# A change to a kernel

A Trainium2 kernel in Tile. Each change is traced through the code before it is run; then its result is given, and at the end why.

## The inputs

The reference program's inputs, by name, type and shape:

~~~text
x: float32 [4, 512, 256]
ctx_768: float32 [4, 64, 192]
L0_xattn_Wq: float32 [256, 256]
L0_xattn_bq: float32 [256]
L0_xattn_Wk: float32 [192, 256]
L0_xattn_bk: float32 [256]
L0_xattn_Wv: float32 [192, 256]
L0_xattn_bv: float32 [256]
L0_xattn_Wo: float32 [256, 256]
L0_xattn_bo: float32 [256]
L0_xattn_ln_g: float32 [256]
L0_xattn_ln_b: float32 [256]
L0_xattn_W1: float32 [256, 1024]
L0_xattn_b1: float32 [1024]
L0_xattn_W2: float32 [1024, 256]
L0_xattn_b2: float32 [256]
L1_xattn_Wq1: float32 [256, 1024]
L1_xattn_Wk1: float32 [256, 1024]
L1_xattn_Wv1: float32 [256, 1024]
L1_xattn_Wo1: float32 [1024, 256]
L1_xattn_bo1: float32 [256]
L1_xattn_Wq2: float32 [256, 1024]
L1_xattn_Wk2: float32 [192, 1024]
L1_xattn_Wv2: float32 [192, 1024]
L1_xattn_Wo2: float32 [1024, 256]
L1_xattn_bo2: float32 [256]
L1_xattn_Wp: float32 [256, 2048]
L1_xattn_bp: float32 [2048]
L1_xattn_Wf: float32 [1024, 256]
L1_xattn_bf: float32 [256]
L1_xattn_g1: float32 [256]
L1_xattn_b1: float32 [256]
L1_xattn_g2: float32 [256]
L1_xattn_b2: float32 [256]
L1_xattn_g3: float32 [256]
L1_xattn_b3: float32 [256]
L2_xattn_pre_w1: float32 [192, 256]
L2_xattn_pre_w2: float32 [256, 256]
L2_xattn_norm_w: float32 [4, 256]
L2_xattn_in_proj_w: float32 [4, 1024, 256]
L2_xattn_conv_w: float32 [4, 512, 4]
L2_xattn_conv_b: float32 [4, 512]
L2_xattn_x_proj_w: float32 [4, 48, 512]
L2_xattn_dt_proj_w: float32 [4, 512, 16]
L2_xattn_dt_proj_b: float32 [4, 512]
L2_xattn_A_log: float32 [4, 512, 16]
L2_xattn_D_param: float32 [4, 512]
L2_xattn_out_proj_w: float32 [4, 256, 512]
L2_xattn_final_norm_w: float32 [256]
L3_xattn_ln1_g: float32 [256]
L3_xattn_ln1_b: float32 [256]
L3_xattn_ln2_g: float32 [256]
L3_xattn_ln2_b: float32 [256]
L3_xattn_ln3_g: float32 [256]
L3_xattn_ln3_b: float32 [256]
L3_xattn_sa_wq: float32 [256, 256]
L3_xattn_sa_bq: float32 [256]
L3_xattn_sa_wk: float32 [256, 256]
L3_xattn_sa_bk: float32 [256]
L3_xattn_sa_wv: float32 [256, 256]
L3_xattn_sa_bv: float32 [256]
L3_xattn_sa_wo: float32 [256, 256]
L3_xattn_sa_bo: float32 [256]
L3_xattn_ca_wq: float32 [256, 256]
L3_xattn_ca_bq: float32 [256]
L3_xattn_ca_wk: float32 [256, 192]
L3_xattn_ca_bk: float32 [256]
L3_xattn_ca_wv: float32 [256, 192]
L3_xattn_ca_bv: float32 [256]
L3_xattn_ca_wo: float32 [256, 256]
L3_xattn_ca_bo: float32 [256]
L3_xattn_mlp_w1: float32 [1024, 256]
L3_xattn_mlp_b1: float32 [1024]
L3_xattn_mlp_w2: float32 [256, 1024]
L3_xattn_mlp_b2: float32 [256]
~~~

## The kernel

This version passes the check below. Parts that the changes do not touch are left out, as marked.

~~~python
from contextlib import ExitStack
import concourse.bass as bass
import concourse.tile as tile
from concourse import mybir
from concourse.masks import make_identity
from concourse._compat import with_exitstack
F32 = mybir.dt.float32
AF = mybir.ActivationFunctionType
ALU = mybir.AluOpType
AX = mybir.AxisListType
PSUM = bass.MemoryType.PSUM
DRAM = bass.MemoryType.DRAM
P = 128
B = 4
T = 512
NT = B * T // P
TPB = T // P
D = 256
DC = D // P
S = 64
CP = 96
H = 16
FF = 1024
L = 4
E = 512
EC = E // P
# ... lines 27 to 40 left out
_COL = {}
# ... lines 42 to 48 left out
class Pieces:
    def __init__(self):
        self.queues = [[], [], []]
        self.front, self.prep, self.fill = self.queues
        self.norms, self.pend = [], []
        self.side, self.aside, self.busy = None, [], False
    def evict(self, norms=1):
        for ev, ps in self.pend:
            ev(ps)
        self.pend.clear()
        for _ in range(norms):
            if self.norms and next(self.norms[0], 0) == 0:
                self.norms.pop(0)
    def go_on(self, n):
        for _ in range(n):
# ... lines 64 to 66 left out
        self.psum, self.place, self.side = psum, place, side
        return self
    def work_aside(self, n=1):
        for _ in range(min(n, len(self.aside))):
            mm, ev = self.aside.pop(0)
            tag, bufs = self.place
            self.pend.append((ev, mm(self.psum.tile([P, T], F32, name="ps_side", tag=tag, bufs=bufs))))
    def work(self, n=1, fill=1):
        for _ in range(n):
            queues = self.queues if fill else self.queues[:2]
            q = next((q for q in queues if q and (q[0][2] is None or q[0][2]())), None)
            if q is None:
                return
            fill -= q is self.fill
            mm, ev, _ = q.pop(0)
            self.pend.append((ev, mm()))
    def until(self, ok):
        for _ in range(200):
# ... lines 85 to 95 left out
def kernel_body(ctx: ExitStack, tc: tile.TileContext, t: dict, out: bass.AP):
    nc = tc.nc
    keep = ctx.enter_context(tc.tile_pool(name="keep", bufs=1))
# ... lines 99 to 102 left out
    ctxT = keep.tile([CP, 2, B, 2, S], F32, name="ctxT")
# ... lines 104 to 108 left out
    def col(name, i=0, n=1):
        at = _COL[name][0] + i
        return cols[:, at : at + n]
# ... lines 112 to 141 left out
    def matmul_k(dst, pairs):
        n = len(pairs)
        for i, (a, b) in enumerate(pairs):
            nc.tensor.matmul(dst, a, b, start=(i == 0), stop=(i == n - 1))
# ... lines 146 to 155 left out
    def transposed(pool, psum, src, name, g=None, bb=None):
# ... lines 157 to 176 left out
    def cross_kv(pool, psum, Wk, Wv, hd, bk=None, bv=None):
        nch = H * hd // P
        hpc = P // hd
        Kbd = pool.tile([P, nch, B, hpc, S], F32, name="Kbd")
        Vbd = pool.tile([P, B, H // 2, 2, hd], F32, name="Vbd")
        nc.gpsimd.memset(Vbd, 0.0)
        if hd == 64:
            nc.gpsimd.memset(Kbd, 0.0)
        for m in range(nch):
            ps = psum.tile([P, T], F32, name="ps_k", tag="pt")
            matmul_k(
                ps[:, : B * S],
                [(Wk[:, c, m * P : (m + 1) * P], ctxT[:, c, :, 0, :]) for c in range(2)],
            )
            psb = ps[:, : B * S].rearrange("p (b s) -> p b s", b=B)
            if hd == 64:
                for j in range(2):
                    q = slice(j * 64, (j + 1) * 64)
                    nc.vector.tensor_copy(Kbd[q, m, :, j, :], psb[q])
            else:
                kT = pool.tile([P, B, S], F32, name="kT_c", tag="kT_c", bufs=2)
                nc.vector.tensor_scalar(kT, psb, col(bk, m), None, ALU.add)
                nc.vector.tensor_mul(
                    Kbd[:, m],
                    kT.unsqueeze(2).broadcast_to([P, B, hpc, S]),
                    col("mask", 0, 8).unsqueeze(1).unsqueeze(3).broadcast_to([P, B, hpc, S]),
                )
        for b in range(B):
            ps = psum.tile([P, 2, T], F32, name="ps_v", tag="big")
            w = H * hd
            for n0 in range(0, w, T):
                n1 = min(w, n0 + T)
                matmul_k(
                    ps[:, n0 // T, : n1 - n0],
                    [(ctxT[:, c, b].rearrange("p r s -> p (r s)"), Wv[:, c, n0:n1]) for c in range(2)],
                )
            psv = ps.rearrange("p a n -> p (a n)")[:, :w].rearrange("p (h r d) -> p h r d", r=2, d=hd)
            for r in range(2):
                q = slice(r * 64, (r + 1) * 64)
                if bv is None:
                    nc.scalar.copy(Vbd[q, b, :, r, :], psv[q, :, r, :])
                else:
                    bvv = bv.rearrange("p (h r d) -> p h r d", r=2, d=hd)
                    nc.vector.tensor_add(Vbd[q, b, :, r, :], psv[q, :, r, :], bvv[q, :, r, :])
        return Kbd, Vbd
# ... lines 222 to 270 left out
    def prefix_pass(pool, tmp, dram, store, A, far, h63, tail, to):
# ... lines 272 to 316 left out
        for l in range(L):
            more = l < L - 1
# ... lines 319 to 359 left out
            def projected(z, m0):
                def project(ps):
# ... lines 362 to 408 left out
            def sizes(m0):
                def mm(ps):
                    for m in range(m0, m0 + 2):
                        nc.tensor.matmul(
                            ps[:, (m - m0) * PT : (m - m0 + 1) * PT],
                            w_dt[:, m * P : (m + 1) * P],
                            xd[:R, :],
                            start=True,
                            stop=True,
                        )
                def ev(ps):
                    for m in range(m0, m0 + 2):
                        nc.scalar.activation(
                            dt[:, m, :],
                            ps[:, (m - m0) * PT : (m - m0 + 1) * PT],
                            AF.Identity,
                            bias=col("l2_dtb", l * EC + m),
                        )
# ... lines 427 to 465 left out
                    ys[m] = pool.tile([P, 2, PT], F32, name="py", tag="py", bufs=1)
# ... lines 467 to 483 left out
            for i in range(NB + (4 if more else 3)):
# ... lines 485 to 488 left out
                if more and 0 <= i - 2 < NB:
# ... lines 490 to 492 left out
                if more and i > NS // 2 and (i - 3) % (NS // 2) == 0:
# ... lines 494 to 500 left out
            if more:
                for _ in range(3):
                    yield
                yield from by_pe(
# ... lines 505 to 517 left out
    def norm(pool, src, b, xns, bias=None, key=None, tag="xn", lag=1):
        mv = pool.tile([P, TPB, 2], F32, name="ln_mv", tag="ln_mv", bufs=3)
        rstd = pool.tile([P, TPB], F32, name="ln_rstd", tag="ln_rstd", bufs=3)
        for j in range(TPB):
            st = pool.tile([P, 6], F32, name="ln_st", tag="ln_st", bufs=4)
            nc.vector.bn_stats(out=st, in_=src[:, b * TPB + j, :])
            nc.vector.bn_aggr(out=mv[:, j, :], in_=st)
            yield
        nc.vector.tensor_scalar(rstd, mv[:, :, 1], EPS, None, ALU.add)
        nc.gpsimd.tensor_tensor(rstd, rstd, mhalf, ALU.pow)
        for _ in range(lag):
            yield
        xn = src if tag is None else pool.tile([P, TPB, D], F32, name=tag, tag=tag)
        for j in range(TPB):
            i = b * TPB + j
            nc.vector.tensor_scalar(
                xn[:, j, :], src[:, i, :], mv[:, j, 0:1], rstd[:, j : j + 1], ALU.subtract, ALU.mult
            )
            if bias is not None:
                add_bias(src, bias, i)
            if j == TPB - 1:
                xns[b if key is None else key] = xn
            yield
    def features(pool, psum, xns, hTs, b, c, ln, tag="hT"):
        def mm():
            if c == 0:
                hTs[b, 0] = pool.tile([P, DC, T], F32, name=tag, tag=tag)
            ps = psum.tile([P, T], F32, name="ps_tr", tag="pt", bufs=2)
            for j in range(TPB):
                nc.tensor.transpose(ps[:, j * P : (j + 1) * P], xns[b][:, j, c * P : (c + 1) * P], ident)
            return ps
        def ev(ps):
            if ln is None:
                nc.vector.tensor_copy(hTs[b, 0][:, c, :], ps)
            else:
                nc.vector.tensor_scalar(
                    hTs[b, 0][:, c, :], ps, col(ln[0], c), col(ln[1], c), ALU.mult, ALU.add
                )
# ... lines 556 to 567 stand in the diff
                matmul_k(ps, [(Wq[:, k, c * P : (c + 1) * P], hTs[b, 0][:, k, :]) for k in range(DC)])
                return ps
            def ev(ps):
                if c == 0:
                    qTs[b] = [pool.tile([P, DC, T], F32, name="qT", tag="qT", bufs=2), 0]
                nc.vector.tensor_scalar(qTs[b][0][:, c, :], ps, col(bq, c), 0.25, ALU.add, ALU.mult)
                qTs[b][1] = c + 1
            return mm, ev, lambda: (b, 1) in hTs
        def queries(b):
            if ln_q is None:
                xns[b] = X[:, b * TPB : (b + 1) * TPB, :]
            todo.prep.extend(features(pool, psum, xns, hTs, b, c, ln_q) for c in range(DC))
            todo.prep.extend(project(b, c) for c in range(DC))
        def out(g, jj):
            i = 2 * g + jj
            b, j = divmod(i, TPB)
            def mm():
                ps = psum.tile([P, T], F32, name="ps_wo", tag="mi", bufs=3)
                matmul_k(ps[:, :D], [(ATs[g][:, c, jj * P : (jj + 1) * P], Wo[:, c, :]) for c in range(DC)])
                return ps
            def ev(ps):
                if ln_q is None:
                    if j == 0:
                        outs[b] = pool.tile([P, TPB, D], F32, name="out0", tag="out0", bufs=2)
                    o = outs[b][:, j, :]
                    nc.vector.tensor_add(o, ps[:, :D], bias_q)
                    nc.gpsimd.tensor_add(X[:, i, :], X[:, i, :], o)
                    add_bias(X, bias_f, i)
                else:
                    nc.vector.tensor_add(X[:, i, :], ps[:, :D], X[:, i, :])
                at["wo"] = i + 1
                if j == TPB - 1:
                    if ln_q is None:
                        xb, n0 = outs[b], 0
                        todo.norms.append(norm(pool, xb, 0, xf, key=b, tag=None))
                    else:
                        todo.norms.append(norm(pool, X, b, xf, bias_f, tag="xf"))
                    todo.prep.extend(features(pool, psum, xf, hF, b, c, ln_f, "hF") for c in range(DC))
            return mm, ev, lambda: g in ATs
        def half(b):
            todo.until(lambda: (b, 1) in hF and at["ff"] == b)
            if g_tiles is None:
                g = pool.tile([P, FF // P, T], F32, name="gT", tag="gT")
                gTs[b] = [g[:, f, :] for f in range(FF // P)]
            else:
                gTs[b] = [g.rearrange("p c (f t) -> p (c f) t", t=T)[:, f, :] for g in g_tiles for f in range(4)]
            for f in range(FF // P):
                ps = psum.tile([P, T], F32, name="ps_f", tag="mi", bufs=3)
                matmul_k(ps, [(W1[:, c, f * P : (f + 1) * P], hF[b, 0][:, c, :]) for c in range(DC)])
                nc.scalar.activation(gTs[b][f], ps, AF.Gelu, bias=col(b1, f))
                if f % 2 == 0:
                    todo.evict(2)
                    todo.work_aside()
                    todo.go_on(1)
            todo.fill.extend(second(b, j) for j in range(TPB))
        def second(b, j):
            i = b * TPB + j
            def mm():
                ps = psum.tile([P, T], F32, name="ps_w2", tag="mi", bufs=3)
                matmul_k(ps[:, :D], [(gTs[b][f][:, j * P : (j + 1) * P], W2[:, f, :]) for f in range(FF // P)])
                return ps
            def ev(ps):
                nc.vector.tensor_add(X[:, i, :], ps[:, :D], X[:, i, :])
                at["ff"] = b + (j == TPB - 1)
                if store is not None:
                    store(i, X[:, i, :])
            return mm, ev, None
        prs = {}
        def scores(i):
            b, j = divmod(i, TPB)
            todo.until(lambda: b in qTs and qTs[b][1] == DC)
            ps = psum.tile([P, 2, T], F32, name="ps_s", tag="big", bufs=1)
            for m in range(2):
                nc.tensor.matmul(
                    ps[:, m, :],
                    qTs[b][0][:, m, j * P : (j + 1) * P],
                    Kbd[:, m, b].rearrange("p h s -> p (h s)"),
# ... lines 645 to 647 left out
            sc = ps.rearrange("p a (h s) -> p (a h) s", s=S)
            nm = pool.tile([P, H], F32, name="nm", tag="nm", bufs=2)
            nc.vector.tensor_reduce(nm, sc, AX.X, ALU.max, negate=True)
            pr = prs[i] = pool.tile([P, H, S], F32, name="pr", tag="pr", bufs=3)
            nc.vector.tensor_add(pr, sc, nm.unsqueeze(2).broadcast_to([P, H, S]))
            nc.scalar.activation(pr, pr, AF.Exp)
        def divided(i):
            pr = prs[i]
            rs = pool.tile([P, H], F32, name="rs", tag="rs", bufs=2)
            nc.vector.tensor_reduce(rs, pr, AX.X, ALU.add)
            nc.vector.reciprocal(rs, rs)
            for h in (slice(0, H // 2), slice(H // 2, H)):
                nc.gpsimd.tensor_mul(pr[:, h], pr[:, h], rs[:, h].unsqueeze(2).broadcast_to([P, H // 2, S]))
        def transposes(i):
            g, jj = divmod(i, 2)
            if jj == 0:
                pTs[g] = pool.tile([P, H // 2, 2, P], F32, name="pT", tag="pT", bufs=2)
            prf = prs.pop(i).rearrange("p h s -> p (h s)")
            for a in range(2):
                pp = psum.tile([P, 4, P], F32, name="ps_pt", tag="pt", bufs=2)
# ... lines 668 to 671 left out
        def through_values(g):
            b = 2 * g // TPB
            po = psum.tile([P, 2, 2 * P], F32, name="ps_o", tag="po", bufs=1)
            pT = pTs.pop(g)
            for m in range(2):
                for k in range(4):
                    nc.tensor.matmul(
                        po[k * 32 : (k + 1) * 32, m, :],
                        Vbd[:, b, m * 4 + k].rearrange("p r d -> p (r d)"),
                        pT[:, m * 4 + k].rearrange("p j n -> p (j n)"),
                        start=True,
                        stop=True,
                    )
            todo.until(lambda: at["wo"] >= 2 * (g - 1))
            AT = ATs[g] = pool.tile([P, 2, 2 * P], F32, name="AT", tag="AT", bufs=2)
# ... lines 687 to 696 stand in the diff
                    if b >= 2:
                        half(b - 2)
                    if b < B - 1:
                        if ln_q is not None:
                            todo.norms.append(norm(pool, X, b + 1, xns, bias_q))
                        queries(b + 1)
                todo.evict(0)
                if i < NT:
                    scores(i)
                todo.work(2)
# ... lines 707 to 710 left out
                todo.evict(3)
                if i < NT:
                    divided(i)
                todo.work(2, 0)
                if i >= 3 and i % 2 == 1:
                    through_values((i - 3) // 2)
            for b in (B - 2, B - 1):
                half(b)
            todo.until(lambda: at["ff"] == B)
            while todo.aside or todo.pend:
# ... lines 721 to 727 stand in the diff
        stride = P // hpc
        spc = 2 if wide else 4
        SPG = 4 * spc
        W2 = 2 * P
        qs, ks, Vs, xns, hTs, pTs, ATs = {}, {}, {}, {}, {}, {}, {}
        todo, pv = Pieces(), []
        if side:
            side(todo.besides, psum, ("pt", 2))
        front, prep, norms = todo.front, todo.prep, todo.norms
        evict, work, until = todo.evict, todo.work, todo.until
        at = {"chunk": -1, "pv": 0, "wo": 0}
        def projected(n, m, k):
            b, g = divmod(n, G)
            name, to = (("q", qs), ("k", ks))[k]
            def mm():
                ps = psum.tile([P, T], F32, name=f"ps_{name}", tag="mi", bufs=1)
                project(ps, k, 4 * g + m, hTs[b, 0])
                return ps
            def ev(ps):
                tl = pool.tile([P, T], F32, name=f"{name}T", tag=f"{name}T", bufs=6)
                project(ps, k, 4 * g + m, None, tl)
                to[4 * n + m] = tl
            return mm, ev, lambda: (b, 1) in hTs and at["chunk"] > 4 * n + m - 6
        def value(n, j):
            b, g = divmod(n, G)
            def mm():
                ps = psum.tile([P, T], F32, name="ps_v", tag="mi", bufs=1)
                values(ps, n, j, hTs[b, 0])
                return ps
            def ev(ps):
                Vs.setdefault(n, [None, 0])
                Vs[n][0] = values(ps, n, j, None, Vs[n][0])
                Vs[n][1] = j + 1
            return mm, ev, lambda: (b, 1) in hTs and at["pv"] >= n - 1
        def projected_out(n, j):
            b, g = divmod(n, G)
            def mm():
                ps = psum.tile([P, T], F32, name="ps_wo", tag="mi", bufs=1)
                matmul_k(
                    ps[:, :D], [(ATs[4 * n + m][:, j * P : (j + 1) * P], Wo[:, 4 * g + m, :]) for m in range(4)]
                )
                return ps
            def ev(ps):
                x = X[:, b * TPB + j, :]
                nc.vector.tensor_add(x, ps[:, :D], x)
                at["wo"] = n + (j == TPB - 1)
            return mm, ev, lambda: 4 * n + 3 in ATs
        def begin(n):
            b, g = divmod(n, G)
            if g == 0:
                prep.extend(features(pool, psum, xns, hTs, b, c, ln) for c in range(DC))
            prep.extend(projected(n, 0, k) for k in range(2))
            prep.extend(value(n, j) for j in range(TPB))
            prep.extend(projected(n, m, k) for m in range(1, 4) for k in range(2))
        def combos(k):
            c, r = divmod(k, spc)
            if wide:
# ... lines 785 to 787 left out
        def scores(k):
            c = k // spc
            at["chunk"] = c
            until(lambda: c in qs and c in ks)
            for h in range(2):
                ps = psum.tile([P, 2, T], F32, name="ps_s", tag="big", bufs=2)
                for x in range(2):
                    i, j = combos(k)[2 * h + x]
                    q = slice(j * stride, (j + 1) * stride)
                    nc.tensor.matmul(ps[:, x, :], qs[c][q, i * P : (i + 1) * P], ks[c][q, :], start=True, stop=True)
                nms[k, h] = ps
        def softmaxed(k):
# ... lines 800 to 803 left out
            for h in range(2):
# ... lines 805 to 807 left out
                for x in range(2):
                    y = 2 * h + x
                    pr = prs[k, y] = pool.tile([P, T], F32, name="pr", tag="pr", bufs=6)
                    nc.scalar.activation(
                        pr, ps[:, x, :], AF.Exp, bias=nm[:, x : x + 1], accum_out=rs[:, y : y + 1]
                    )
        def transposes(k, h):
            c, r = divmod(k, spc)
            hc = 2 * c + combos(k)[0][0] // 2
            for x in range(2 * h, 2 * h + 2):
                i, j = combos(k)[x]
                if (hc, j) not in pTs:
                    pTs[hc, j] = pool.tile([P, TPB, W2], F32, name="pT", tag="pT", bufs=2 * hpc)
                pr = prs.pop((k, x))
                pp = psum.tile([P, TPB, P], F32, name="ps_pt", tag="pt", bufs=2)
# ... lines 823 to 830 left out
        def through_values(n_c):
            for _ in range(min(n_c, len(pv))):
                hc, t4 = pv.pop(0)
# ... lines 834 to 838 left out
                for j in range(hpc):
                    h = m * hpc + j
                    nc.tensor.matmul(
                        ps_o[0][j * stride : (j + 1) * stride, half * W2 : (half + 1) * W2],
# ... lines 843 to 847 left out
                if t4 == TPB - 1:
                    for j in range(hpc):
                        pTs.pop((hc, j))
                    if half == 1:
                        finish(c)
        def finish(c):
            n, m = divmod(c, 4)
            if c >= 6:
                until(lambda: at["wo"] > (c - 6) // 4)
            AT = pool.tile([P, T], F32, name="AT", tag="AT", bufs=6)
            nc.scalar.copy(AT, ps_o[0])
            rs = sums.pop(c)
            def mm():
                ps = psum.tile([P, T], F32, name="ps_rs", tag="mi", bufs=1)
                for i in range(TPB):
                    for j in range(hpc):
                        nc.tensor.matmul(
                            ps[j * stride : (j + 1) * stride, i * P : (i + 1) * P],
                            rs[:, hpc * i + j : hpc * i + j + 1].broadcast_to([P, stride]),
                            ident,
                            start=True,
                            stop=True,
                        )
                return ps
            def ev(ps):
                nc.vector.tensor_mul(AT, ps, AT)
                ATs[c] = AT
            front.insert(0, (mm, ev, None))
            if m == 3:
                at["pv"] = n + 1
                front.extend(projected_out(n, j) for j in range(TPB))
        with tc.manual_schedule():
            for _ in norm(pool, X, 0, xns, bias):
                pass
            begin(0)
            K = NG * SPG
# ... lines 884 to 893 stand in the diff
                evict()
                back = k and k <= K
                if back:
                    transposes(k - 1, 0)
                todo.work_aside()
                if k < K:
                    scores(k)
                    softmaxed(k)
                if back and k % spc == 0:
                    rs = sums[k // spc - 1]
                    nc.vector.reciprocal(rs, rs)
                if wide:
                    work()
                    evict(0)
                todo.go_on(1)
                through_values(lead // 2)
                evict(0)
# ... lines 911 to 913 left out
                work()
                evict()
                if back:
                    transposes(k - 1, 1)
                todo.go_on(1)
                todo.work_aside()
                through_values(lead // 2)
                evict(0)
                work()
                if back and (wide or (k - 1) % 2 == 1):
# ... lines 924 to 929 stand in the diff
                evict()
                todo.go_on(1)
            assert todo.empty() and not pv
    def project_T(psum, dst, W, hT, scale=None, bias=None, m0=0):
        for m in range(0, dst.shape[1], 2):
            ps = psum.tile([P, 2, T], F32, name="ps_q", tag="big")
            for k in range(2):
                at = (m0 + m + k) * P
                matmul_k(ps[:, k, :], [(W[:, c, at : at + P], hT[:, c, :]) for c in range(DC)])
            if bias is None:
                affine(dst[:, m : m + 2, :], ps, scale)
            else:
                for k in range(2):
                    b_col = col(bias, m0 + m + k)
                    if scale is None:
                        nc.vector.tensor_scalar(dst[:, m + k, :], ps[:, k, :], b_col, None, ALU.add)
                    else:
                        nc.vector.tensor_scalar(dst[:, m + k, :], ps[:, k, :], b_col, scale, ALU.add, ALU.mult)
    def add_bias(x_res, bias, i):
        nc.gpsimd.tensor_add(x_res[:, i, :], x_res[:, i, :], bias)
    def layer0(X, w8, side):
        with ExitStack() as st:
            wp = st.enter_context(tc.tile_pool(name="w0", bufs=1))
            pool = st.enter_context(tc.tile_pool(name="a0", bufs=1))
            Wkv = pool.tile([P, 2, 2, D], F32, name="Wkv", tag="hF")
# ... lines 955 to 957 left out
            Wq = load_w(wp, "L0_Wq", [P, DC, D])
# ... lines 959 to 963 left out
            Wo = load_w(wp, "L0_Wo", [P, DC, D])
            W1 = load_w(w8, "L0_W1", [P, DC, FF], tag="w8")
            W2 = load_w(w8, "L0_W2", [P, FF // P, D], tag="w8")
            g_tiles = [w8.tile([P, DC, FF], F32, name="g0", tag="w8") for _ in range(2)]
            bv, bo, b2 = (row(wp, n) for n in ("l0_bv", "l0_bo", "l0_b2"))
            with tc.tile_pool(name="ps0k", bufs=2, space=PSUM) as psum:
                Kbd, Vbd = cross_kv(pool, psum, Wk, Wv, 16, "l0_bk", bv)
            with tc.tile_pool(name="ps0", bufs=1, space=PSUM) as psum:
                cross_stage(
                    X, pool, psum, Kbd, Vbd, Wq, "l0_bq", Wo, W1, "l0_b1", W2,
                    None, ("l0_g", "l0_b"), bo, b2, side=side, g_tiles=g_tiles,
                )
    def layer1(X, wp, w, ws, side, res):
        with ExitStack() as st:
            pool = st.enter_context(tc.tile_pool(name="a1s", bufs=1))
            psum = st.enter_context(tc.tile_pool(name="ps1s", bufs=1, space=PSUM))
            bo1 = row(pool, "l1_bo1")
            def project(ps, k, m, hT, to=None):
                if hT is not None:
                    W = w[("Wq1", "Wk1")[k]]
                    matmul_k(ps, [(W[:, c, m * P : (m + 1) * P], hT[:, c, :]) for c in range(DC)])
                else:
                    nc.scalar.activation(to, ps, AF.Identity, scale=1.0 if k else 0.125)
            def values(ps, n, j, hT, V=None):
                g = n % 2
                if hT is not None:
                    matmul_k(
                        ps, [(hT[:, c, j * P : (j + 1) * P], w["Wv1"][:, c, g * T : (g + 1) * T]) for c in range(DC)]
                    )
                    return None
                if j == 0:
                    V = pool.tile([P, TPB, T], F32, name="V", tag="V", bufs=2)
                affine(V[:, j, :], ps)
                return V
            def at_end():
# ... lines 999 to 1002 left out
        with ExitStack() as st:
# ... lines 1004 to 1008 left out
            pn = ws.enter_context(tc.tile_pool(name="a1n", bufs=1))
            bf, xns = row(pn, "l1_bf"), {}
# ... lines 1011 to 1013 left out
            Kbd, Vbd = cross_kv(pool, psum, w["Wk2"], w["Wv2"], 64)
            stats = ln_stats(pool, X, 0)
            for b in range(B):
                hT = ln_T(pool, psum, X, stats, b, "l1_g2", "l1_b2")
# ... lines 1018 to 1034 left out
    def gated_stage(X, pool, pn, psum, w, xns, bias, side, hT):
        hTs, gTs = {}, {}
        todo = Pieces()
        def second(b, j):
            i = b * TPB + j
            def mm():
                ps = psum.tile([P, T], F32, name="ps_w2", tag="o", bufs=2)
                matmul_k(
                    ps[:, :D], [(gTs[b][:, f, j * P : (j + 1) * P], w["Wf"][:, f, :]) for f in range(FF // P)]
                )
                return ps
            def ev(ps):
                nc.vector.tensor_add(X[:, i, :], ps[:, :D], X[:, i, :])
            return mm, ev, None
        def result(b, c):
            def mm():
                ps = psum.tile([P, T], F32, name="ps_tr", tag="pt", bufs=2)
                for j in range(TPB):
                    nc.tensor.transpose(ps[:, j * P : (j + 1) * P], X[:, b * TPB + j, c * P : (c + 1) * P], ident)
                return ps
            def ev(ps):
                if c:
                    nc.vector.tensor_copy(hT[:, c, b, :], ps)
                else:
                    nc.scalar.copy(hT[:, c, b, :], ps)
# ... lines 1060 to 1103 left out
        nc.scalar.activation(dst, src, AF.Softplus, bias=bias)
    def layer2(hT, A, far, h63, tail, X, fw, wl, late):
        with ExitStack() as st:
# ... lines 1107 to 1378 left out
            def maps(i, k):
                n, pair, s2, _ = where(i)
# ... lines 1381 to 1473 left out
            with tc.manual_schedule():
                for i in range(first, last):
# ... lines 1476 to 1478 left out
                    if 0 <= n < NU and r == 0:
                        starts.append(step(n, 1))
                    if 0 <= n < NU and r == LAG + 1:
                        starts.append(gate(n))
                    if r == PS and 0 <= n + 1 < NU:
                        starts.append(step(n + 1, 0))
                    if i in (first, first + 8) or 0 <= n < NU - 2 and r == FS:
                        active.append(front(0 if i == first else 1 if i < 0 else n + 2))
                    if (NU - B + 1) * US <= i < NU * US and r == 20:
                        active.append(tokens(n - 1 - (NU - B)))
                    if i == NU * US + 2:
                        active.append(tokens(B - 1))
# ... lines 1491 to 1524 left out
                        advance()
                    for j in (i - 3, i - 2):
                        if 0 <= j < NU * US and on_gpsimd(j) == (j == i - 3):
                            add_up(j)
                    if not closing:
                        advance()
                    if main:
                        outputs_here(i)
                    if 1 <= i + 2 < NU * US:
                        begin(i + 2)
# ... lines 1535 to 1541 stand in the diff
            Wck = load_w(wp, "L3_ck", [CP, 2, D], CP)
            Wcv = load_w(wp, "L3_cv", [CP, 2, D], CP)
            Wco = load_w(wp, "L3_co", [P, DC, D])
            W1 = load_w(wp, "L3_w1", [P, DC, FF])
            W2 = load_w(wp, "L3_w2", [P, FF // P, D])
            bv, bo, cbv, cbo, mb2 = (row(wp, n) for n in ("l3_bv", "l3_bo", "l3_cbv", "l3_cbo", "l3_mb2"))
            with tc.tile_pool(name="a3s", bufs=1) as pool, tc.tile_pool(name="ps3s", bufs=1, space=PSUM) as psum:
                V2 = [pool.tile([P, TPB, T], F32, name=f"V{i}") for i in range(2)]
                for v in V2:
                    nc.gpsimd.memset(v, 0.0)
                def project(ps, k, m, hT, to=None):
                    if hT is not None:
                        matmul_k(ps, [(wa["qk"[k]][:, c, m * P : (m + 1) * P], hT[:, c, :]) for c in range(DC)])
                    elif k == 0:
                        nc.vector.tensor_scalar(to, ps, col("l3_bq", m), 0.25, ALU.add, ALU.mult)
                    else:
                        nc.vector.tensor_scalar(to, ps, col("l3_bk", m), None, ALU.add)
                def values(ps, n, j, hT, V=None):
                    if hT is not None:
                        matmul_k(ps[:, :D], [(hT[:, c, j * P : (j + 1) * P], wa["v"][:, c, :]) for c in range(DC)])
                        return None
                    V = V2[n % 2]
                    nc.vector.tensor_add(
                        V.rearrange("p c (h r) -> p c h r", r=32)[:, j, :, :16],
                        ps[:, :D].rearrange("p (h r) -> p h r", r=16),
# ... lines 1567 to 1582 stand in the diff
    h63 = hT_pool.tile([P, L, B, EC, NS], F32, name="h63")
    tail = hT_pool.tile([P, L, B, EC, 3], F32, name="tail")
    A = hT_pool.tile([P, L, EC, NS], F32, name="A")
    Af = A.rearrange("p l c s -> p (l c s)")
    nc.scalar.activation(Af, col("l2_A", 0, L * EC * NS), AF.Exp)
    nc.vector.tensor_scalar(Af, Af, 2e-24, -1.0, ALU.max, ALU.mult)
    far = hT_pool.tile([P, B], F32, name="far")
    nc.gpsimd.memset(far, 1e26)
    class Beside:
        def __init__(self, stack):
            self.stack = stack
            self.pool = stack.enter_context(tc.tile_pool(name="pre", bufs=1))
            self.tmp = self.pool
            self.now = None
            store = hT.rearrange("p c b t -> p (c b t)")
            self.steps = prefix_pass(
                self.pool, lambda: self.tmp, predram, store, A, far, h63, tail, lambda: self.now
# ... lines 1600 to 1604 left out
        def last(self, pool, n):
            self.tmp = pool
            for _ in range(n):
                if next(self.steps, 0) == 0:
                    return
    with ExitStack() as st:
        predram = st.enter_context(tc.tile_pool(name="prescr", bufs=2, space=DRAM))
        wp = st.enter_context(tc.tile_pool(name="w8", bufs=4))
        xp = st.enter_context(tc.tile_pool(name="X1", bufs=1))
        X = xp.tile([P, NT, D], F32, name="X")
        side = Beside(st.enter_context(ExitStack()))
        layer0(X, wp, side)
        w = {n: load_l1(wp, n) for n in ("Wq1", "Wk1", "Wv1", "Wo1")}
        layer1(X, wp, w, st, side, hT)
    with ExitStack() as st:
        xp = st.enter_context(tc.tile_pool(name="X3", bufs=1))
        X = xp.tile([P, NT, D], F32, name="X")
        fw = row(xp, "l2_fw")
        wl = st.enter_context(tc.tile_pool(name="w2", bufs=1))
        wa = {}
        def late():
            wa["q"] = load_w(wl, "L3_q", [P, DC, 512], tag="inx")
            ko = wl.tile([P, 2, 1024], F32, name="w_ko", tag="dg")
            wa["v"] = load_w(wl, "L3_v", [P, DC, D], tag="dD", bufs=2)
            for k, n in enumerate("ko"):
# ... lines 1630 to 1636 stand in the diff
        return v.reshape(-1, P).T
    def heads(w):
        o = np.zeros(w.shape[:-1] + (H, 32), np.float32)
        o[..., :16] = w.reshape(w.shape[:-1] + (H, 16))
        return o.reshape(w.shape[:-1] + (H * 32,))
    l0, l1, l2, l3 = ({k[9:]: v for k, v in a.items() if k.startswith(f"L{i}_xattn_")} for i in range(4))
    c = {
        "l0_bq": vec(l0["bq"]), "l0_bk": vec(l0["bk"]), "l0_g": vec(l0["ln_g"]), "l0_b": vec(l0["ln_b"]),
        "l0_b1": vec(l0["b1"]),
        "l1_g1": vec(l1["g1"]), "l1_b1": vec(l1["b1"]), "l1_g2": vec(l1["g2"]), "l1_b2": vec(l1["b2"]),
        "l1_g3": vec(l1["g3"]), "l1_b3": vec(l1["b3"]), "l1_bp": vec(l1["bp"]),
# ... lines 1648 to 1651 left out
        "l3_g1": vec(l3["ln1_g"]), "l3_b1": vec(l3["ln1_b"]), "l3_g2": vec(l3["ln2_g"]), "l3_b2": vec(l3["ln2_b"]),
        "l3_g3": vec(l3["ln3_g"]), "l3_b3": vec(l3["ln3_b"]),
        "l3_bq": vec(heads(l3["sa_bq"])), "l3_bk": vec(heads(l3["sa_bk"])),
        "l3_cbq": vec(l3["ca_bq"]), "l3_cbk": vec(l3["ca_bk"]), "l3_mb1": vec(l3["mlp_b1"]),
        "mask": np.repeat(np.eye(8, dtype=np.float32), 16, axis=0),
    }
    r = {
        "l0_bv": l0["bv"], "l0_bo": l0["bo"], "l0_b2": l0["b2"], "l1_bo1": l1["bo1"], "l1_bo2": l1["bo2"],
# ... lines 1660 to 1662 left out
    ctxT = a["ctx_768"].transpose(2, 0, 1)
    o = {
        "x": a["x"],
        "cols": np.concatenate([c[n] for n, _ in _COLS], axis=1),
        "rows": np.stack([r[n] for n in _ROWS]),
        "ctxT": np.stack([ctxT, ctxT], axis=2),
# ... lines 1669 to 1675 left out
    o.update({f"L0_{n}": l0[n] for n in ("Wq", "Wk", "Wv", "Wo", "W1", "W2")})
    o.update({f"L1_{n}": l1[n] for n in ("Wq1", "Wk1", "Wv1", "Wo1", "Wq2", "Wk2", "Wv2", "Wo2", "Wp", "Wf")})
    return {k: np.ascontiguousarray(v) for k, v in o.items()}
def kernel(**inputs):
    import numpy as np
    import concourse.bacc as bacc
    from concourse.bass_utils import run_bass_kernel_spmd
# ... lines 1683 to 1688 left out
    out = nc.dram_tensor("out_0", (B, T, D), F32, kind="ExternalOutput").ap()
# ... lines 1690 to 1693 left out
~~~

## The check

Each version is built for the chip and then run in the instruction-level simulator with its race detector on. The run must end, and the outputs must be finite and agree with the reference within bounds. A version can fail by a data race, a semaphore race, a deadlock, NaN or inf, wrong values, a read of memory that it has not written, or a refusal by the build. The simulator fills memory that was never written with NaN and refuses most reads of bytes that still belong to an earlier tile. Tile gives a tile its slot at its first write; tiles of one tag take their slots in the order in which the code first writes them, while other ready work may be reordered; a deadlock over slots is found when the kernel is built.

## Change 1, to the kernel above

~~~diff
--- before.py
+++ after.py
@@ -556,12 +556,14 @@
             if c == DC - 1:
                 hTs[b, 1] = True
         return mm, ev, lambda: b in xns
-    def cross_stage(X, pool, psum, Kbd, Vbd, Wq, bq, Wo, W1, b1, W2, ln_q, ln_f, bias_q, bias_f, store=None, side=None, g_tiles=None):
+    def cross_stage(X, pool, psum, Kbd, Vbd, Wq, bq, Wo, W1, b1, W2, ln_q, ln_f, bias_q, bias_f, store=None, side=None, g_tiles=None, begun=None):
         xns, hTs, xf, hF, qTs, pTs, ATs, outs, gTs = {}, {}, {}, {}, {}, {}, {}, {}, {}
         todo = Pieces()
         if side:
             side(todo.besides, psum, ("mi", 3))
         at = {"wo": 0, "ff": 0}
+        if begun:
+            qTs[0] = begun
         def project(b, c):
             def mm():
                 ps = psum.tile([P, T], F32, name="ps_q", tag="mi", bufs=3)
@@ -687,10 +689,11 @@
             nc.scalar.copy(AT, po)
             todo.front.extend(out(g, jj) for jj in range(2))
         with tc.manual_schedule():
-            if ln_q is not None:
-                for _ in norm(pool, X, 0, xns, bias_q):
-                    pass
-            queries(0)
+            if not begun:
+                if ln_q is not None:
+                    for _ in norm(pool, X, 0, xns, bias_q):
+                        pass
+                queries(0)
             for i in range(NT + 3):
                 b, j = divmod(i, TPB)
                 if i < NT and j == 0:
@@ -721,7 +724,7 @@
                 todo.work_aside()
                 todo.evict(0)
             assert todo.empty()
-    def self_stage(X, pool, psum, wide, project, values, Wo, ln, bias, at_end=None, side=None):
+    def self_stage(X, pool, psum, wide, project, values, Wo, ln, bias, at_end=None, side=None, follows=None, tail=None, fill=None):
         G = 2 if wide else 1
         NG = G * B
         hpc = 2 if wide else 4
@@ -884,10 +887,15 @@
             lead = 4 if wide else 2
             for k in range(K + 4):
                 n, r = divmod(k, SPG)
+                if fill and k == K - SPG:
+                    todo.fill.extend(fill(psum))
                 if k < K and r == 0:
                     if n < NG - 1:
                         begin(n + 1)
-                    elif at_end:
+                    else:
+                        if follows:
+                            norms.append(follows)
+                    if n == NG - 1 and at_end:
                         prep.append((lambda: None, lambda ps: at_end(), None))
                     if n % G == 0 and n // G < B - 1:
                         norms.append(norm(pool, X, n // G + 1, xns, bias, lag=6 if side else 1))
@@ -924,6 +932,15 @@
                     c, r1 = divmod(k - 1, spc)
                     hc = 2 * c + combos(k - 1)[0][0] // 2
                     pv.extend((hc, t4) for t4 in range(TPB))
+            if tail:
+                more = tail(psum)
+                todo.evict(0)
+                while at["wo"] < NG or more:
+                    work()
+                    if more and (more[0][2] is None or more[0][2]()):
+                        mm, ev, _ = more.pop(0)
+                        todo.pend.append((ev, mm()))
+                    evict(0)
             until(lambda: at["wo"] == NG)
             while todo.side or todo.aside or todo.pend:
                 todo.work_aside()
@@ -1535,7 +1552,7 @@
                     if not closing:
                         advance()
                 assert not active and len(banks) == 2
-    def layer3(X, wa):
+    def layer3(X, wa, wl):
         with ExitStack() as st:
             wp = st.enter_context(tc.tile_pool(name="w3", bufs=1))
             Wcq = load_w(wp, "L3_cq", [P, DC, D])
@@ -1567,16 +1584,72 @@
                         bv.rearrange("p (h r) -> p h r", r=16),
                     )
                     return V
-                self_stage(X, pool, psum, False, project, values, wa["o"], ("l3_g1", "l3_b1"), bo)
+                Kbd = hT.rearrange("p c b t -> p (c b t)").rearrange("p (m b h s) -> p m b h s", m=DC, b=B, h=8)
+                Vbd = wl.tile([P, B, H // 2, 2, 16], F32, name="Vbd", tag="inz")
+                q0 = wl.tile([P, DC, T], F32, name="qT0", tag="out")
+                nc.gpsimd.memset(Vbd, 0.0)
+                kTs, xns, hTs, qT0, spread = {}, {}, {}, [None, 0], set()
+                def blocks():
+                    mask = col("mask", 0, 8).unsqueeze(2).broadcast_to([P, 8, S])
+                    for m in range(DC):
+                        while m not in kTs:
+                            yield
+                        for b in range(B):
+                            nc.gpsimd.tensor_mul(
+                                Kbd[:, m, b], kTs[m][:, b, :].unsqueeze(1).broadcast_to([P, 8, S]), mask
+                            )
+                            yield
+                        spread.add(m)
+                    yield from norm(pool, X, 0, xns, cbo)
+                def key(psum, m):
+                    def mm():
+                        ps = psum.tile([P, T], F32, name="ps_k", tag="mi", bufs=1)
+                        matmul_k(ps[:, : B * S], [(Wck[:, c, m * P : (m + 1) * P], ctxT[:, c, :, 0, :]) for c in range(2)])
+                        return ps
+                    def ev(ps):
+                        kT = pool.tile([P, B, S], F32, name="kT_c", tag="kT_c", bufs=1)
+                        nc.vector.tensor_scalar(kT.rearrange("p b s -> p (b s)"), ps[:, : B * S], col("l3_cbk", m), None, ALU.add)
+                        kTs[m] = kT
+                    return mm, ev, lambda: m == 0 or m - 1 in spread
+                def value(psum, b):
+                    def mm():
+                        ps = psum.tile([P, T], F32, name="ps_v", tag="mi", bufs=1)
+                        matmul_k(ps[:, :D], [(ctxT[:, c, b].rearrange("p r s -> p (r s)"), Wcv[:, c, :]) for c in range(2)])
+                        return ps
+                    def ev(ps):
+                        psv = ps[:, :D].rearrange("p (h r d) -> p h r d", r=2, d=16)
+                        bvv = cbv.rearrange("p (h r d) -> p h r d", r=2, d=16)
+                        for r in range(2):
+                            q = slice(r * 64, (r + 1) * 64)
+                            nc.vector.tensor_add(Vbd[q, b, :, r, :], psv[q, :, r, :], bvv[q, :, r, :])
+                    return mm, ev, None
+                def query(psum, c):
+                    def mm():
+                        ps = psum.tile([P, T], F32, name="ps_q", tag="pt", bufs=2)
+                        matmul_k(ps, [(Wcq[:, k, c * P : (c + 1) * P], hTs[0, 0][:, k, :]) for k in range(DC)])
+                        return ps
+                    def ev(ps):
+                        qT0[0] = q0
+                        nc.vector.tensor_scalar(qT0[0][:, c, :], ps, col("l3_cbq", c), 0.25, ALU.add, ALU.mult)
+                        qT0[1] = c + 1
+                    return mm, ev, lambda: (0, 1) in hTs
+                def contexts(psum):
+                    return [key(psum, 0)] + [value(psum, b) for b in range(B)] + [key(psum, 1)]
+                def tail(psum):
+                    return [
+                        features(pool, psum, xns, hTs, 0, c, ("l3_g2", "l3_b2")) for c in range(DC)
+                    ] + [query(psum, c) for c in range(DC)]
+                self_stage(
+                    X, pool, psum, False, project, values, wa["o"], ("l3_g1", "l3_b1"), bo,
+                    follows=blocks(), tail=tail, fill=contexts,
+                )
             with tc.tile_pool(name="a3c", bufs=1) as pool:
-                with tc.tile_pool(name="ps3k", bufs=2, space=PSUM) as psum:
-                    Kbd, Vbd = cross_kv(pool, psum, Wck, Wcv, 16, "l3_cbk", cbv)
                 def store(i, x):
                     nc.sync.dma_start(out=out[i // TPB, (i % TPB) * P : (i % TPB + 1) * P, :], in_=x)
                 with tc.tile_pool(name="ps3c", bufs=1, space=PSUM) as psum:
                     cross_stage(
                         X, pool, psum, Kbd, Vbd, Wcq, "l3_cbq", Wco, W1, "l3_mb1", W2,
-                        ("l3_g2", "l3_b2"), ("l3_g3", "l3_b3"), cbo, mb2, store,
+                        ("l3_g2", "l3_b2"), ("l3_g3", "l3_b3"), cbo, mb2, store, begun=qT0,
                     )
     hT_pool = ctx.enter_context(tc.tile_pool(name="hT_pool", bufs=1))
     hT = hT_pool.tile([P, DC, B, T], F32, name="hT_res")
@@ -1630,7 +1703,7 @@
                 wa[n] = ko[:, k, :].rearrange("p (c n) -> p c n", c=(DC, 4)[k])
                 nc.sync.dma_start(out=wa[n], in_=t[f"L3_{n}"].rearrange("(c p) n -> p c n", p=P))
         layer2(hT, A, far[:, 0:1], h63, tail, X, fw, wl, late)
-        layer3(X, wa)
+        layer3(X, wa, wl)
 def _layout(a):
     import numpy as np
     def vec(v):
~~~

### Trace

1. Hunks in order.
 - `cross_stage` gains `begun`; `qTs[0] = begun`, and the opening `norm` and `queries(0)` are skipped when it is set.
 - `self_stage` gains `follows`, `tail` and `fill`. At `k == K - SPG` the `fill` queue grows; at the last chunk group `follows` joins `norms`; after the k loop a new loop runs `work()` beside the list from `tail(psum)`.
 - `layer3` receives `wl`. `Kbd` becomes a view of `hT`, `Vbd` takes wl tag `inz`, `q0` takes wl tag `out`. New helpers are `blocks`, `key` (PSUM `mi`, SBUF `kT_c`), `value` (`mi`), `query` (`pt`), `contexts` and `tail`. The `ps3k` pool and its `cross_kv` call go.
 - The call site passes `wl`.

2. Shapes. `hT` is [128, 2, 4, 512], 4096 floats per partition. The view (m b h s) is 2·4·8·64 = 4096, which fits exactly. `cross_stage` reads `Kbd[:, m, b].rearrange("p h s -> p (h s)")`, 512 contiguous columns. `Vbd` is 4·8·2·16 = 1024 floats, as `cross_kv` made for hd = 16. `q0` is 2·512 = 1024 floats, the shape of the old `qT`.

3. Are all bytes of `Kbd` rewritten over the old `hT`? `nc.gpsimd.tensor_mul(Kbd[:, m, b], ...)` covers [P, 8, 64] for 2 m and 4 b, 8 blocks of 512, which is 4096. The mask is 0 or 1 and `kT` is finite, so off-head columns become zero. Every block is written before `cross_stage` if `blocks` finishes (step 6). `hT` is passed as input to `layer2`, whose code precedes `layer3`; inside `layer3` the parameter `hT` of `project` and `values` is a separate name for `hTs[b, 0]`. The same tile is accessed through a view, so Tile orders the overwrite after the earlier reads.

4. Is `Vbd` fully written? `nc.gpsimd.memset(Vbd, 0.0)` comes first, then `tensor_add(Vbd[q, b, :, r, :], psv[q, :, r, :], bvv[q, :, r, :])` for r = 0 and 1, each [64, 8, 16]. That matches `cross_kv` with w = 256. One input is PSUM and one SBUF, so the two-PSUM-input limit of the Trainium skill's PSUM page is kept. The new GpSimd operations touch only SBUF: `kTs`, the mask column, `Kbd` and `Vbd`.

5. PSUM and slots. The printed tags of `self_stage` are `mi` 1 bank, `pt` 2 and `big` 2×2; the new code adds no tag. `mi` has one buffer, so with two `mi` tiles before an eviction the second would wait for that eviction. `key` and `value` enter through `work()`, one item per call, and the printed calls are each followed by `evict()` or by the next iteration's `evict()`. In the tail loop `work()` can open one `mi` tile, while the second item is `features` or `query`, both tagged `pt`; `evict(0)` then runs both evictions. No second `mi` tile is opened. The bodies at lines 85 to 95 (`until`) and 911 to 913 are left out.

6. Does the tail loop terminate? Its `evict(0)` never advances `norms`, so `features` needs `0 in xns` to hold already, or to come through an unseen path. Here G = 1, NG = 4, SPG = 16, K = 64. At k = 48 `fill` receives key 0, values 0 to 3 and key 1, and `norms` receives `blocks`.
 - Iterations 48 to 67 give two printed `evict()` calls each, about 40 advances, and two `work()` calls each, about 40 items.
 - `blocks` needs 4 yields for m = 0, 4 for m = 1, then `norm` yields 4 + 1 + 4 = 9, in all 17 plus waiting.
 - Queue load: group 3's `prep` was 2 + 2 + 4 + 6 = 14 items, started at k = 32. With about 8 front items (4 sums, 4 output projections), that is 22 against 32 work slots before k = 48. Chunk 15 also cannot be scored without its projections.
 - Key 0 therefore runs near k = 48 to 50. Its spreading takes about two and a half iterations while the values run. Even with front bursts of about 5 items per group, key 1 runs near k = 54, its blocks end near 57, and the norm ends near 62. The last iteration is 67.
 The margin is about five iterations, ten advances. `xns[0]` is set before `tail`.

7. Can key 1 deadlock on `kT_c` with one slot? Its gate is `m - 1 in spread`. `spread.add(0)` follows all four multiplies that read kT 0, so the first write of kT 1 comes after those readers in program order. `while m not in kTs: yield` does not block the build; it lets `work()` proceed. The four values stand between the two keys in the queue and have no gate.

8. Does the early norm read a finished X block 0? `finish(6)` requires `at["wo"] > 0`, meaning that `projected_out(0, 3)` has been evicted. Chunk 6 is well past by k = 48, before `blocks` reaches `norm`. Later output projections touch only blocks 1 to 3. `add_bias(src, bias, i)` adds `cbo` once here, and the skipped `norm(pool, X, 0, xns, bias_q)` does not add it again. `bias_q` for blocks 1 to 3 is still added by the norms from `cross_stage`.

9. `xn` and `hT` slots of `a3s`. The previous `xn` is block 3's; its transposes were the first prep items of `begin(3)`, done before chunk 12 could be scored at k = 48. The previous `hT` tile is read by the projections and values of group 3. All six later projections stand behind the values in `prep` and must run before chunk 15 is scored. The tail's `features` tile is first written after the k loop, so all those readers precede it.

10. Tail loop by hand. Trip 1: feature 0 is ready. Trip 2: feature 1, whose `ev` sets `hTs[0, 1]`. Trips 3 and 4: query 0 and 1 write both halves of `q0`, with `col("l3_cbq", c)` and 0.25 as in `project`. `qT0` ends as `[q0, 2]`. Meanwhile `work()` drains what is left of `projected_out(3, j)`, gated on `15 in ATs`. That gate opens once the sum inserted by `finish(15)` is evicted. The loop exits when `at["wo"] == 4` and `more` is empty.

11. Does `cross_stage` accept it? `qTs[b][1] == DC` holds at i = 0, and `qTs[0][0]` is `q0` in `wl`, which outlives `a3s`. The b = 1 norm and queries are still issued at i = 0, because `b < B - 1`. Nothing printed reads `hTs[0]` or `xns[0]` there except block 0's skipped pieces. Layer 0 passes no `begun`, and its path is unchanged.

12. Layer 1 passes none of `follows`, `tail` and `fill`. The split `else` and `if n == NG - 1 and at_end` give the old behaviour.

13. Space. `a3s` grows by `kT_c`, 256 floats, 1 KiB. `a3c` loses `Kbd` (16 KiB) and `Vbd` (4 KiB). The first users of `inz` and `out` are left out, so whether those tags already have 4 KiB slots is not visible and the total cannot be formed. Reuse of a slot there follows the end of its layer2 reads. `late` uses `inx`, `dg` and `dD`, and its printed lines do not reload `inz` or `out`.

14. Weighing. No printed line shows a fault. The riskiest new access is the tail's reading of `xns[0]` under `evict(0)`, closed by the two `evict()` calls per iteration from k = 48, about 40 against 17 plus waits. Next is `Kbd` over `hT`, closed by the eight full-block writes and tile tracking. The residual risk is the unseen size of the `inz` and `out` slots and the SBUF total. The forecast is that the version passes.

Verdict before the run: it passes the check (chance of passing: 82 in 100).

### Result

The version passed the check.

## Why change 1 passed

A near version deadlocked:

~~~text
DeadlockException: Deadlock detected!
Tile kT_c_25286 (needed by I-25287, InstTensorScalarPtr from kernel.py::1610) is waiting for a slot of tag 'kT_c' (without tag= or offset=, a tile's tag is its name) of pool 'a3s' (bufs=1); all of that tag's slots are held by kT_c_25262.
Tile ps_v_25327 (needed by I-25328, InstMatmult from kernel.py::145) is waiting for a slot of tag 'mi' of pool 'ps3s' (bufs=1); all of that tag's slots are held by ps_k_25283.
If the tiles on a line above must be live at the same time, raise bufs= for their tag or give some of them another tag.
  line 1762, in kernel: with tile.TileContext(nc) as tc:
~~~

From that version to this one:

~~~diff
--- before.py
+++ after.py
@@ -888,5 +888,5 @@
             for k in range(K + 4):
                 n, r = divmod(k, SPG)
-                if fill and k == K - 2 * SPG:
+                if fill and k == K - SPG:
                     todo.fill.extend(fill(psum))
                 if k < K and r == 0:
@@ -1589,5 +1589,5 @@
                 q0 = wl.tile([P, DC, T], F32, name="qT0", tag="out")
                 nc.gpsimd.memset(Vbd, 0.0)
-                kTs, xns, hTs, qT0 = {}, {}, {}, [None, 0]
+                kTs, xns, hTs, qT0, spread = {}, {}, {}, [None, 0], set()
                 def blocks():
                     mask = col("mask", 0, 8).unsqueeze(2).broadcast_to([P, 8, S])
@@ -1600,4 +1600,5 @@
                             )
                             yield
+                        spread.add(m)
                     yield from norm(pool, X, 0, xns, cbo)
                 def key(psum, m):
@@ -1610,5 +1611,5 @@
                         nc.vector.tensor_scalar(kT.rearrange("p b s -> p (b s)"), ps[:, : B * S], col("l3_cbk", m), None, ALU.add)
                         kTs[m] = kT
-                    return mm, ev, None
+                    return mm, ev, lambda: m == 0 or m - 1 in spread
                 def value(psum, b):
                     def mm():
@@ -1634,5 +1635,5 @@
                     return mm, ev, lambda: (0, 1) in hTs
                 def contexts(psum):
-                    return [key(psum, m) for m in range(DC)] + [value(psum, b) for b in range(B)]
+                    return [key(psum, 0)] + [value(psum, b) for b in range(B)] + [key(psum, 1)]
                 def tail(psum):
                     return [
~~~

`kT_c` has `bufs=1`, so key 1's first write has to wait for every reader of key 0's tile, and with those readers earlier in the traced order it cannot block them. Those readers are the four `nc.gpsimd.tensor_mul` calls for m = 0 in `blocks()`. `spread.add(m)` is reached only after all four, and key 1's condition `lambda: m == 0 or m - 1 in spread` holds back both its matmul and its eviction until then. The order key 0, four values, key 1 gives `work()` ungated pieces meanwhile.

The near version returned `mm, ev, None`, listed both keys together, and queued them at `K - 2 * SPG`, which is k = 32. `blocks()` joins `norms` only at k = 48. Key 1's `tensor_scalar` was therefore traced before any multiply that reads kT 0. The message shows this: `kT_c_25286` waits for the one slot held by `kT_c_25262`. Key 1's PSUM tile, `ps_k_25283`, is read by that blocked write, so it keeps the single `mi` slot, and `ps_v_25327` waits behind it.

The rule comes from the stated slot behaviour and the message: a one-slot tag cannot take its next tile before the readers of the previous one. That the code's own order decides under `manual_schedule` is inferred from the deadlock; no printed line states it. The gate alone secures this. Whether the later queueing or the new order would suffice without it was not run.

On a chip. No chip run of this version is shown, and a pass in the simulator leaves that open.

The trace in hindsight. The forecast was right. Step 7 decided it: it named the one-slot `kT_c`, the gate and `spread.add(0)` after four multiplies, which is what the near version lacked. Recounted: `blocks` yields 4 + 4 + 9 = 17, k = 48 to 67 gives 20 iterations and 40 printed advances, and group 3's `prep` holds 14 items. Step 14 ranked the `xns[0]` margin above the slot hazard, though step 7 had closed the latter. The pass settles step 13's open doubt on the `inz` and `out` slots and the SBUF total, and the end of the tail loop in step 6. Steps 5 and 13 rested on left-out lines; step 6's timing of key 0 and key 1 was an estimate.

To carry over. When a hand-scheduled queue writes a tile of a one-buffer tag and a separate generator reads it, check that the next write is gated on a flag set after the last read of the previous tile, not merely on the data existing.
